# A change to a kernel

A Trainium2 kernel in Tile for eight cores. Each change is traced through the code before it is run; then its result is given, and at the end why.

## The inputs

From the reference program:

~~~python
kernel_name = 'mk_metaformer_d1_conv_nhwc384_1a5eb8'
_drawn_inputs = setup_float32
def setup_float32(seed: int = 0):
    np.random.seed(seed)
    _w = jnp.asarray
    def _rec_inputs():
        import jax
        import jax.numpy as jnp
        _gk = jax.random.key(0)
        x = -0.0005963 + 1.001 * jax.random.normal(jax.random.fold_in(_gk, 1), (8, 32, 32, 384), jnp.float32)
        return x
    x = _rec_inputs()
    def _L0_conv_setup():
        import jax, jax.numpy as jnp
        import numpy as np
        B, H, W, DIM = (8, 32, 32, 384)
        HEAD_DIM = 32
        NUM_HEADS = DIM // HEAD_DIM
        ATTN_DIM = NUM_HEADS * HEAD_DIM
        GP_NUM = 20
        key = jax.random.key(0)
        k1, k2, k3, k4 = jax.random.split(key, 4)
        x = jax.random.normal(k1, (B, H, W, DIM), dtype=jnp.float32)
        W_qkv = jax.random.normal(k2, (DIM, 3 * ATTN_DIM), dtype=jnp.float32) * DIM ** (-0.5)
        gp_w = jax.random.normal(k3, (GP_NUM, DIM), dtype=jnp.float32) * DIM ** (-0.5)
        t_param = jnp.ones((1,), dtype=jnp.float32)
        W_proj = jax.random.normal(k4, (ATTN_DIM, DIM), dtype=jnp.float32) * ATTN_DIM ** (-0.5)
        return {'x': x, 'W_qkv': W_qkv, 'gp_w': gp_w, 't_param': t_param, 'W_proj': W_proj}
    _L0_conv_all = _L0_conv_setup()
    _L0_conv_in = {k: v for k, v in _L0_conv_all.items() if k in ('W_qkv', 'gp_w', 't_param', 'W_proj', )}
    del _L0_conv_all
    def _L0_ffn_setup():
        import jax, jax.numpy as jnp
        import numpy as np
        D_MODEL = 384
        D_FF = 1536
        key = jax.random.key(0)
        k_x, k1, k2, k3, k4 = jax.random.split(key, 5)
        std = 0.02
        return {'x': jax.random.normal(k_x, (16, 2048, D_MODEL), dtype=jnp.float32), 'c_fc_1': std * jax.random.normal(k1, (1536, 32), dtype=jnp.float32), 'c_fc_2': std * jax.random.normal(k2, (1, 12), dtype=jnp.float32), 'c_proj_1': std * jax.random.normal(k3, (32, 1536), dtype=jnp.float32), 'c_proj_2': std * jax.random.normal(k4, (12, 1), dtype=jnp.float32)}
    _L0_ffn_all = _L0_ffn_setup()
    _L0_ffn_in = {k: v for k, v in _L0_ffn_all.items() if k in ('c_fc_1', 'c_fc_2', 'c_proj_1', 'c_proj_2', )}
    del _L0_ffn_all
    return {
        "x": x,
        "L0_conv_W_qkv": _L0_conv_in["W_qkv"],
        "L0_conv_gp_w": _L0_conv_in["gp_w"],
        "L0_conv_t_param": _L0_conv_in["t_param"],
        "L0_conv_W_proj": _L0_conv_in["W_proj"],
        "L0_ffn_c_fc_1": _L0_ffn_in["c_fc_1"],
        "L0_ffn_c_fc_2": _L0_ffn_in["c_fc_2"],
        "L0_ffn_c_proj_1": _L0_ffn_in["c_proj_1"],
        "L0_ffn_c_proj_2": _L0_ffn_in["c_proj_2"],
    }
def setup_float32(seed=0):
    import zlib
    import numpy as np
    out = dict(_drawn_inputs(seed))
    spreads = {}
    factors = {'L0_conv_gp_w': 8.0,
     'L0_ffn_c_fc_1': 8.0,
     'L0_ffn_c_fc_2': 8.0,
     'L0_ffn_c_proj_1': 8.0,
     'L0_ffn_c_proj_2': 8.0}
    for name, (base, spread) in spreads.items():
        noise = np.random.default_rng([zlib.crc32(name.encode()), seed]).standard_normal(out[name].shape)
        drawn = base * np.exp(spread * noise) if base else spread * noise
        out[name] = jnp.asarray(drawn.astype(out[name].dtype))
    for name, factor in factors.items():
        out[name] = (out[name] * factor).astype(out[name].dtype)
    return out
def setup_inputs():
    return {k: jnp.asarray(v).astype(jnp.bfloat16) for k, v in setup_float32(0).items()}
~~~

## The kernel

This version passes the check below.

~~~python
from concourse import bass, mybir
from concourse.masks import make_identity
from concourse.replica_groups import get_cc_xor_peer_info
BF = mybir.dt.bfloat16
F32 = mybir.dt.float32
AF = mybir.ActivationFunctionType
ALU = mybir.AluOpType
AX = mybir.AxisListType
NH = 12
NT = 8
GP = 20
SCALE = 32.0 ** -0.5
LEAD0 = 12
LEAD = 16
RAMP = (1, 9, 17, 25)
EARLY = 8
SEQ = [0, 2, 1, 3, 4, 6, 5, 7, 8, 10, 9, 11]
NDUP = 5
NWARM = 20
NKEEP = 128
PERM = [0, 2, 4, 6, 1, 3, 5, 7]
CHUNKS = [[0], [1], [2, 3], [4, 5], [6, 7]]
def input_shard_spec():
    return {"x": (("core_a", "core_b", "hbm"), None, None, None)}
def kernel(tc, ins, outs):
    nc = tc.nc
    x = ins["x"]
    out = outs[0]
    with tc.sbuf_pool(name="sb", bufs=1) as sb, tc.psum_pool(name="ps", bufs=2) as ps, \
            tc.sbuf_pool(name="wk", bufs=2) as wk:
        epool_cm = tc.sbuf_pool(name="ep", bufs=1)
        ep = epool_cm.__enter__()
        def pst(tag, dt=F32):
            n = 1024 if tag == "g" else 512
            return ps.tile([128, n if dt == F32 else 2 * n], dt, name="ps_" + tag, tag=tag,
                           bufs={"s": 3, "g": 2, "z": 1}[tag])
        xsb = sb.tile([128, NT, 416], BF, name="xsb")
        xv = x[0].rearrange("h w c -> (h w) c").rearrange("(t p) c -> p t c", p=128)
        tp = sb.tile([128, 1], BF, name="tp")
        wx = sb.tile([128, 3, 1184], BF, name="wx")
        gpin = sb.tile([GP, NH, 32], BF, name="gpin")
        wpx = sb.tile([128, 4, 416], BF, name="wpx")
        wpn = sb.tile([128, 3, 416], BF, name="wpn")
        f1 = sb.tile([128, 12, 32], BF, name="f1")
        p1 = sb.tile([32, 1536], BF, name="p1")
        c2 = sb.tile([32, 12], BF, name="c2")
        c2p = sb.tile([128, 12], BF, name="c2p")
        ms = tc.manual_schedule()
        ms.__enter__()
        nc.sync.dma_start(out=xsb[:, 0:2, 0:384], in_=xv[:, 0:2, :])
        nc.scalar.dma_start(out=xsb[:, 2:4, 0:384], in_=xv[:, 2:4, :])
        nc.sync.dma_start(out=xsb[:, 4:6, 0:384], in_=xv[:, 4:6, :])
        nc.scalar.dma_start(out=xsb[:, 6:8, 0:384], in_=xv[:, 6:8, :])
        nc.gpsimd.dma_start(out=tp[:], in_=ins["L0_conv_t_param"][:].unsqueeze(0).broadcast_to([128, 1]))
        nc.scalar.dma_start(out=gpin[:], in_=ins["L0_conv_gp_w"][:, :].flatten().rearrange("(h g d) -> g h d", h=NH, g=GP))
        nc.scalar.dma_start(out=c2[:], in_=ins["L0_ffn_c_fc_2"][:, :].broadcast_to([32, 12]))
        nc.sync.dma_start(out=wx[:, :, 0:1152], in_=ins["L0_conv_W_qkv"].rearrange("(k p) c -> p k c", p=128))
        nc.sync.dma_start(out=c2p[:], in_=ins["L0_ffn_c_proj_2"].rearrange("e o -> o e").broadcast_to([128, 12]))
        nc.sync.dma_start(out=wpn[:, :, 0:384], in_=ins["L0_conv_W_proj"].rearrange("(k p) c -> p k c", p=128))
        def late_loads():
            for q in range(4):
                nc.sync.dma_start(out=wpx[32 * q:32 * q + 32, :, 0:384],
                                  in_=ins["L0_conv_W_proj"][256:384, :].rearrange("(h d) c -> d h c", d=32))
            nc.sync.dma_start(out=f1[:], in_=ins["L0_ffn_c_fc_1"].rearrange("(i p) j -> p i j", p=128))
            nc.sync.dma_start(out=p1[:], in_=ins["L0_ffn_c_proj_1"][:, :])
        ident = sb.tile([128, 128], BF, name="ident")
        make_identity(nc, ident[:])
        mhalf = sb.tile([128, 4], F32, name="mhalf")
        nc.gpsimd.memset(mhalf[:], -0.5)
        mone = sb.tile([128, 4], F32, name="mone")
        nc.gpsimd.memset(mone[:], -1.0)
        ones = sb.tile([128, 32], BF, name="ones")
        nc.vector.memset(ones[:], 1.0)
        bd = sb.tile([128, 3, 4, GP], BF, name="bd")
        nc.vector.memset(bd[:], 0.0)
        gwt = sb.tile([128, NT, NH, 32], BF, name="gwt")
        nc.gpsimd.memset(gwt[:, :, :, GP:32], 0.0)
        gwzt = ep.tile([128, 2, 2, NT, 64], BF, name="gwzt")
        nc.vector.memset(gwzt[:], 0.0)
        epst = sb.tile([128, 1], F32, name="epst")
        nc.vector.memset(epst[:], 1e-6)
        tf = sb.tile([128, 4], F32, name="tf")
        rt = sb.tile([128, 1], F32, name="rt")
        dummy = sb.tile([128, 1], F32, name="dummy")
        nc.scalar.activation(tf[:, 0:1], tp[:], AF.Abs)
        nc.scalar.activation(tf[:, 1:2], tf[:, 0:1], AF.Exp, scale=-1.0)
        nc.scalar.activation(tf[:, 1:2], tf[:, 1:2], AF.Ln, bias=1.0)
        nc.scalar.activation(tf[:, 2:3], tp[:], AF.Relu)
        wz = ep.tile([128, 512], BF, name="wz")
        nc.vector.memset(wz[:], 0.0)
        pw = pst("g")
        def warm(n):
            for i in range(n):
                nc.tensor.matmul(pw[:, 0:512], lhsT=wz[:, 0:128], rhs=wz[:], start=True, stop=True)
        warm(NWARM)
        def warm_z(n):
            p = pst("z")
            for i in range(n):
                nc.tensor.matmul(p[:], lhsT=wz[:, 0:128], rhs=wz[:], start=True, stop=True)
        K1 = sb.tile([32, 32, 12], BF, name="K1")
        K2 = sb.tile([128, 32, 12], BF, name="K2")
        cs = sb.tile([32, 1], F32, name="cs")
        BDP = {}
        def make_bd(part):
            if part == 0:
                pg = BDP["p"] = pst("z", BF)
                for Q in range(3):
                    nc.tensor.transpose(pg[:, Q * 32:Q * 32 + GP],
                                        gpin[:, 4 * Q:4 * Q + 4, :].rearrange("g h d -> g (h d)"), ident[0:GP, 0:GP])
                return
            pg = BDP["p"]
            for j in range(4):
                r = slice(32 * j, 32 * j + 32)
                nc.vector.tensor_copy(bd[r, :, j, :], pg[r, 0:96].rearrange("p (q g) -> p q g", q=3)[:, :, 0:GP])
        def make_k():
            nc.vector.reduce_sum(cs[:], c2[:], axis=AX.X)
            nc.vector.tensor_scalar(cs[:], cs[:], 1.0 / 384.0, None, ALU.mult)
            nc.vector.tensor_scalar(K1[:], K1[:], cs[:], None, ALU.subtract)
        def make_m():
            pm = pst("z", BF)
            for kc in range(3):
                nc.tensor.transpose(pm[:, kc * 32:kc * 32 + 32],
                                    K1[:].rearrange("p j e -> p (j e)")[:, kc * 128:kc * 128 + 128], ident[0:32, 0:32])
            nc.vector.tensor_copy(wx[:, :, 1152:1184], pm[:, 0:96].rearrange("p (k j) -> p k j", k=3))
        mv = sb.tile([128, NT, 2], F32, name="mv")
        rstd = sb.tile([128, NT], F32, name="rstd")
        std = sb.tile([128, NT], F32, name="std")
        xh = sb.tile([128, NT, 384], BF, name="xh")
        xT = sb.tile([128, 3, 1024], BF, name="xT")
        pT = [pst("s", BF) for _ in range(3)]
        def l_stats(t):
            st = wk.tile([128, 6], F32, name="st", bufs=8)
            nc.vector.bn_stats(st[:], xsb[:, t, 0:384])
            return st
        def l_norm(t):
            nc.vector.tensor_scalar(xh[:, t, :], xsb[:, t, 0:384], mv[:, t, 0:1], rstd[:, t:t + 1], ALU.subtract, ALU.mult)
            for kc in range(3):
                nc.tensor.transpose(pT[kc][:, t * 128:(t + 1) * 128], xh[:, t, kc * 128:(kc + 1) * 128], ident[:])
        def l_rstd(a):
            nc.gpsimd.tensor_scalar(rstd[:, a], mv[:, a, 1], 1e-6, None, ALU.add)
            nc.gpsimd.tensor_tensor(rstd[:, a], rstd[:, a], mhalf[:, 0:4], ALU.pow)
        make_bd(0)
        sts = [l_stats(t) for t in range(4)]
        for t in range(4):
            nc.vector.bn_aggr(mv[:, t, :], sts[t][:])
        l_rstd(slice(0, 4))
        sts = [l_stats(t) for t in range(4, 8)]
        for t in range(4):
            nc.vector.bn_aggr(mv[:, 4 + t, :], sts[t][:])
        l_rstd(slice(4, 8))
        nc.gpsimd.affine_select(out=K1[:], in_=c2[:].unsqueeze(1).to_broadcast([32, 32, 12]), pattern=[[-1, 32], [0, 12]],
                                compare_op=ALU.is_equal, fill=0.0, base=0, channel_multiplier=1)
        for t in range(4):
            l_norm(t)
        make_bd(1)
        for t in range(4, 8):
            l_norm(t)
        warm(5)
        nc.scalar.activation(dummy[:], tf[:, 2:3], AF.Exp, scale=-1.0)
        nc.vector.tensor_copy(xT[:, 0, :], pT[0][:])
        nc.scalar.copy(xT[:, 1, :], pT[1][:])
        nc.vector.tensor_copy(xT[:, 2, :], pT[2][:])
        qkT = sb.tile([128, 3328], F32, name="qkT", tag="big", bufs=1)
        qkv_ = qkT[:].bitcast(BF)[:, 0:6144].rearrange("p (q w n) -> p q w n", q=3, w=2)
        qkR = ep.tile([128, 3, 2, 1024], BF, name="qkR")
        def rot_qk(Q):
            for a, b in ((0, 64), (64, 0)):
                nc.sync.dma_start(out=qkR[a:a + 64, Q, :, :], in_=qkv_[b:b + 64, Q, :, :])
        def qk_half(Q, w, half, tag, eng, p=None, po=0):
            if p is None:
                p = pst(tag)
            for kc in range(3):
                nc.tensor.matmul(p[:, po:po + 512], lhsT=wx[:, kc, w * 384 + Q * 128:w * 384 + Q * 128 + 128],
                                 rhs=xT[:, kc, half * 512:half * 512 + 512], start=(kc == 0), stop=(kc == 2))
            d = qkv_[:, Q, w, half * 512:half * 512 + 512]
            if eng == "a":
                nc.scalar.copy(d, p[:, po:po + 512])
            elif eng == "v":
                nc.vector.tensor_copy(d, p[:, po:po + 512])
        def qk_chunk(Q, w, c8):
            p = pst("s")
            for kc in range(3):
                nc.tensor.matmul(p[:, 0:128], lhsT=wx[:, kc, w * 384 + Q * 128:w * 384 + Q * 128 + 128],
                                 rhs=xT[:, kc, c8 * 128:c8 * 128 + 128], start=(kc == 0), stop=(kc == 2))
            nc.scalar.copy(qkv_[:, Q, w, c8 * 128:c8 * 128 + 128], p[:, 0:128])
        E = {}
        Z = {}
        GT = {}
        GZ = {}
        D = {}
        PVP = {}
        VV = {}
        nrm = sb.tile([128, 2, NH * NT], F32, name="nrm")
        rz = nrm[:, 0, :].rearrange("p (h t) -> p h t", h=NH)
        gwT = sb.tile([128, 3, 1024], BF, name="gwT")
        gwR = ep.tile([128, 3, 1024], BF, name="gwR")
        vsb = sb.tile([128, NT, 384], BF, name="vsb")
        outT = sb.tile([128, NH, 256], BF, name="outT")
        def s_half(h, mt, half):
            Q, j = divmod(SEQ[h], 4)
            src = qkv_
            if half == 0:
                E[h, mt] = ep.tile([128, 1024], BF, name="E", tag="E", bufs=29)
            elif h > 0 or mt >= NDUP:
                j = (j + 2) % 4
                src = qkR
            r = slice(32 * j, 32 * j + 32)
            p = pst("s")
            nc.tensor.matmul(p[:], lhsT=src[r, Q, 1, mt * 128:mt * 128 + 128],
                             rhs=src[r, Q, 0, half * 512:half * 512 + 512], start=True, stop=True)
            nc.scalar.activation(E[h, mt][:, half * 512:half * 512 + 512], p[:], AF.Exp, scale=SCALE)
        ZP = {}
        def zp_bank(w):
            if w not in ZP:
                ZP[w] = pst("z")
            return ZP[w]
        FRESH = {}
        def fresh(w):
            f = FRESH.setdefault(w, True)
            FRESH[w] = False
            return f
        def keep_warm(w, n):
            st = FRESH.get(w, True)
            nc.tensor.matmul(zp_bank(w)[:, 0:n], lhsT=wz[:, 0:128], rhs=wz[:, 0:n], start=st, stop=True,
                             skip_group_check=True)
        def z_part(h, mt):
            z = zp_bank(h - 2)
            st = fresh(h - 2)
            for nt in range(NT):
                nc.tensor.matmul(z[:, 256 + nt * 32:288 + nt * 32], lhsT=E[h, mt][:, nt * 128:nt * 128 + 128], rhs=ones[:],
                                 start=(st and nt == 0), stop=(mt == NT - 1), skip_group_check=True)
        def gz_buf(h):
            return gwzt[:, SEQ[h] % 2, (h // 4 * 2 + h % 2) % 2]
        def z_rec(h):
            nc.vector.reciprocal(rz[:, h, :], zp_bank(h - 2)[:, 256:512].rearrange("p (t c) -> p t c", c=32)[:, :, 0])
            o = 32 * (SEQ[h] % 2)
            nc.gpsimd.tensor_tensor(gz_buf(h)[:, :, o:o + GP], gwt[:, :, SEQ[h], 0:GP],
                                    rz[:, h, :].unsqueeze(2).to_broadcast([128, NT, GP]), ALU.mult)
        def z_tr(h, eng="a"):
            p = pst("s", BF)
            hi = SEQ[h] % 4 // 2
            for u in range(4):
                for half in range(2):
                    r = 64 * ((hi + half) % 2)
                    nc.tensor.transpose(p[r:r + 64, u * 128:u * 128 + 128], gz_buf(h)[:, 4 * half + u, :], ident[:],
                                        tile_position=(0, r))
            GT[h] = ep.tile([128, 512], BF, name="gzT", bufs=2)
            if eng == "a":
                nc.scalar.copy(GT[h][:], p[:, 0:512])
            else:
                nc.vector.tensor_copy(GT[h][:], p[:, 0:512])
        def g_half(h, mt, half):
            Q, j = divmod(SEQ[h], 4)
            src = gwT
            if half == 0:
                GZ[h, mt] = pst("g")
            else:
                j = (j + 2) % 4
                src = gwR
            r = slice(32 * j, 32 * j + 32)
            nc.tensor.matmul(GZ[h, mt][:, half * 512:half * 512 + 512], lhsT=src[r, Q, mt * 128:mt * 128 + 128],
                             rhs=GT[h][r, :], start=True, stop=True)
        def ttr(h, mt):
            if mt == 0:
                D[h] = wk.tile([128, NT], F32, name="D", bufs=3)
            e = E[h, mt]
            nc.vector.tensor_tensor_reduce(out=e[:], in0=GZ[h, mt][:], in1=e[:], scale=1.0, scalar=1e-8, op0=ALU.mult,
                                           op1=ALU.add, accum_out=D[h][:, mt:mt + 1])
        def vprep(h, a, b):
            rd = wk.tile([128, NT], F32, name="rd", bufs=3)
            n = b - a
            nc.gpsimd.tensor_tensor(rd[:, 0:n], D[h][:, a:b], mone[:, 0:n], ALU.pow)
            vv = wk.tile([128, 4, 32], BF, name="vv", bufs=3)
            nc.gpsimd.tensor_tensor(vv[:, 0:n, :], vsb[:, a:b, 32 * SEQ[h]:32 * SEQ[h] + 32],
                                    rd[:, 0:n].unsqueeze(2).to_broadcast([128, n, 32]), ALU.mult)
            for m in range(a, b):
                VV[h, m] = vv[:, m - a, :]
        def pv(h, mt):
            z = zp_bank(h)
            st = fresh(h)
            for q in range(4):
                nc.tensor.matmul(z[32 * q:32 * q + 32, 0:256], lhsT=VV[h, mt],
                                 rhs=E[h, mt][:, q * 256:q * 256 + 256], start=st, stop=(mt == NT - 1),
                                 tile_position=(0, 32 * q), skip_group_check=True)
        def pv_evac(h):
            nc.scalar.copy(outT[:, SEQ[h], :], zp_bank(h)[:, 0:256])
        LGE = {}
        def lg_part(Q, half, p=None, po=0, part=3):
            if p is None:
                p = pst("s")
            for u in range(4 if part & 1 else 0):
                t = 4 * half + u
                nc.tensor.matmul(p[:, po + u * 80:po + u * 80 + 80], lhsT=qkv_[:, Q, 0, t * 128:t * 128 + 128],
                                 rhs=bd[:, Q, :, :].rearrange("p j g -> p (j g)"), start=True, stop=True,
                                 skip_group_check=True)
            if not part & 2:
                return
            lg = wk.tile([128, 16, GP], BF, name="lge")
            nc.scalar.activation(lg[:].rearrange("p a g -> p (a g)"), p[:, po:po + 320], AF.Exp, scale=rt[:])
            LGE[Q, half] = lg
        gsum = nrm[:, 1, :].rearrange("p (q f a) -> p q f a", q=3, f=2)
        def lg_norm(Q, half):
            lg = LGE[Q, half]
            s = gsum[:, Q, half, :]
            nc.vector.reduce_sum(s, lg[:], axis=AX.X)
            nc.vector.reciprocal(s, s)
            nc.gpsimd.tensor_tensor(gwt[:, 4 * half:4 * half + 4, 4 * Q:4 * Q + 4, 0:GP],
                                    lg[:].rearrange("p (t j) g -> p t j g", t=4),
                                    s.rearrange("p (t j) -> p t j", t=4).unsqueeze(3).to_broadcast([128, 4, 4, GP]), ALU.mult)
        def lg_tr(Q, eng):
            p = pst("s", BF)
            for t in range(NT):
                nc.tensor.transpose(p[:, t * 128:t * 128 + 128],
                                    gwt[:, t, 4 * Q:4 * Q + 4, :].rearrange("p j g -> p (j g)"), ident[:])
            if eng == "a":
                nc.scalar.copy(gwT[:, Q, :], p[:])
            else:
                nc.vector.tensor_copy(gwT[:, Q, :], p[:])
            for a, b in ((0, 64), (64, 0)):
                nc.sync.dma_start(out=gwR[a:a + 64, Q, :], in_=gwT[b:b + 64, Q, :])
        nc.vector.tensor_tensor(tf[:, 1:2], tf[:, 1:2], tf[:, 2:3], ALU.add)
        nc.vector.reciprocal(rt[:], tf[:, 1:2])
        nc.vector.scalar_tensor_tensor(std[:], mv[:, :, 1], 1e-6, rstd[:], ALU.add, ALU.mult)
        make_k()
        pq = pst("g")
        pk = pst("g")
        qk_half(0, 0, 0, None, "a", pq, 0)
        qk_half(0, 1, 0, None, "v", pk, 0)
        qk_half(0, 0, 1, None, "a", pq, 512)
        qk_half(0, 1, 1, None, "v", pk, 512)
        rot_qk(0)
        late_loads()
        make_m()
        warm_z(3)
        FV = {}
        def f_v(t):
            u = t % 2
            if u == 0:
                FV["p"] = pst("g")
            p = FV["p"]
            for kc in range(3):
                nc.tensor.matmul(p[:, u * 512:u * 512 + 416], lhsT=xT[:, kc, t * 128:t * 128 + 128],
                                 rhs=wx[:, kc, 768:1184], start=(kc == 0), stop=(kc == 2))
            if u == 1:
                pv3 = p[:].rearrange("p (u c) -> p u c", u=2)
                nc.vector.tensor_copy(vsb[:, t - 1:t + 1, :], pv3[:, :, 0:384])
                for v in range(2):
                    nc.vector.tensor_scalar(xsb[:, t - 1 + v, 384:416], pv3[:, v, 384:416], std[:, t - 1 + v:t + v], None,
                                            ALU.mult)
        def f_lg():
            p = pst("g")
            for part in (1, 2):
                for half in range(2):
                    lg_part(0, half, p, 512 * half, part)
        def f_qk(Q, w, half):
            if half == 0:
                FV["qk"] = pst("g")
            p = FV["qk"]
            qk_half(Q, w, half, None, None, p, 512 * half)
            if half == 1:
                nc.vector.tensor_copy(qkv_[:, Q, w, :], p[:])
        fill = {0: [(f_v, 0)], 1: [(f_v, 1)], 2: [(f_lg,)], 3: [(f_v, 2), (lg_norm, 0, 0)], 4: [(f_v, 3), (lg_norm, 0, 1)],
                5: [(f_qk, 1, 0, 0)], 6: [(f_qk, 1, 0, 1), (lg_tr, 0, "v")], 7: [(f_v, 4)], 8: [(f_v, 5)],
                9: [(z_rec, 0), (f_qk, 1, 1, 0)], 10: [(z_tr, 0, "v"), (f_qk, 1, 1, 1), (rot_qk, 1), (f_v, 6)], 11: [(f_v, 7)]}
        for e in range(LEAD0):
            s_half(*divmod(e, NT), 0)
            s_half(*divmod(e, NT), 1)
            if e >= 2 and e - 2 < NT:
                z_part(0, e - 2)
            for f, *ar in fill.get(e, []):
                f(*ar)
        f1T = sb.tile([64, 6, 128], BF, name="f1T")
        p1T = sb.tile([128, 12, 32], BF, name="p1T")
        WPT = wk.tile([128, 3, 384], BF, name="wpT", bufs=1)
        def x_f1():
            p = pst("s", BF)
            for k in range(6):
                nc.tensor.transpose(p[0:64, k * 128:k * 128 + 128], f1[:, 2 * k:2 * k + 2, :].rearrange("p i j -> p (i j)"),
                                    ident[:])
            nc.scalar.copy(f1T[:].rearrange("p k i -> p (k i)"), p[0:64, 0:768])
        def x_p1():
            p = pst("s", BF)
            for i in range(12):
                nc.tensor.transpose(p[:, i * 32:i * 32 + 32], p1[:, i * 128:i * 128 + 128], ident[0:32, 0:32])
            nc.scalar.copy(p1T[:].rearrange("p i j -> p (i j)"), p[:, 0:384])
        def x_wpt(kc):
            p = pst("s", BF)
            for Q in range(3):
                nc.tensor.transpose(p[:, Q * 128:Q * 128 + 128], wpn[:, Q, kc * 128:kc * 128 + 128], ident[:])
            nc.scalar.copy(WPT[:, kc, :], p[:, 0:384])
        def x_wpm():
            p = pst("s")
            for Q in range(2):
                for kc in range(3):
                    nc.tensor.matmul(p[:, Q * 32:Q * 32 + 32], lhsT=WPT[:, kc, 128 * Q:128 * Q + 128], rhs=wx[:, kc, 1152:1184],
                                     start=(Q == 0 and kc == 0), stop=(kc == 2), skip_group_check=True)
            for h in range(4):
                for kc in range(3):
                    for q in range(4):
                        nc.tensor.matmul(p[32 * q:32 * q + 32, 64 + h * 32:96 + h * 32],
                                         lhsT=WPT[:, kc, 256 + 32 * h:288 + 32 * h], rhs=wx[:, kc, 1152:1184],
                                         start=False, stop=(kc == 2), tile_position=(0, 32 * q), skip_group_check=True)
            nc.scalar.copy(wpn[:, 0:2, 384:416], p[:, 0:64].rearrange("p (h j) -> p h j", h=2))
            nc.scalar.copy(wpx[:, :, 384:416], p[:, 64:192].rearrange("p (h j) -> p h j", h=4))
        def x_k2():
            for r in range(4):
                rr = slice(32 * r, 32 * r + 32)
                nc.gpsimd.affine_select(out=K2[rr], in_=c2p[rr].unsqueeze(1).to_broadcast([32, 32, 12]),
                                        pattern=[[-1, 32], [0, 12]], compare_op=ALU.is_equal, fill=0.0, base=0,
                                        channel_multiplier=1)
        t32 = {}
        def x_gelu_table():
            nc.scalar.activation(dummy[:], tf[:, 2:3], AF.Gelu)
        outN = sb.tile([128, 2, 4, 256], BF, name="outN")
        PA = {}
        def x_nat(h):
            Q, j = divmod(SEQ[h], 4)
            for q in range(4):
                nc.sync.dma_start(out=outN[32 * j:32 * j + 32, Q, q, :], in_=outT[32 * q:32 * q + 32, SEQ[h], :])
        def x_proj(t):
            if not t32:
                t32["t"] = sb.tile([128, 3328], F32, name="t32", tag="big", bufs=1)
            p = pst("s")
            for Q in range(2):
                nc.tensor.matmul(p[:, 0:416], lhsT=outN[:, Q, t // 2, (t % 2) * 128:(t % 2) * 128 + 128],
                                 rhs=wpn[:, Q, :], start=(Q == 0), stop=False, skip_group_check=True)
            nc.tensor.matmul(p[:, 0:416], lhsT=ident[:], rhs=xsb[:, t, :], start=False, stop=True, skip_group_check=True)
            nc.scalar.copy(t32["t"][:, t * 416:t * 416 + 416], p[:, 0:416])
        okb = sb.tile([128, 2, 2 * NH * NT], BF, name="okb")
        fsum = sb.tile([1, 1], F32, name="fsum")
        flag = sb.tile([1, 1], mybir.dt.int32, name="flag")
        COND = {}
        def x_range():
            n = nrm[:].rearrange("p a b -> p (a b)")
            nc.gpsimd.tensor_scalar(okb[:, 0, :], n, 2.0 ** -60, None, ALU.is_ge)
            nc.gpsimd.tensor_scalar(okb[:, 1, :], n, 2.0 ** 60, None, ALU.is_le)
            nc.gpsimd.tensor_tensor(okb[:, 0, :], okb[:, 0, :], okb[:, 1, :], ALU.mult)
        def x_flag():
            p = pst("s")
            nc.tensor.matmul(p[0:1, 0:2 * NH * NT], lhsT=ones[:, 0:1], rhs=okb[:, 0, :], start=True, stop=True)
            nc.vector.reduce_sum(fsum[:], p[0:1, 0:2 * NH * NT], axis=AX.X)
            nc.vector.tensor_scalar(flag[:], fsum[:], 128.0 * 2 * NH * NT - 0.5, None, ALU.is_lt)
        def x_cond():
            COND["v"] = nc.values_load(flag[0:1, 0:1],
                                       skip_runtime_bounds_check_because="only a branch condition, never an address")
        extras = {}
        def add(s, f, *a):
            extras.setdefault(s, []).append((f, a))
        for w in range(2):
            for c8 in range(8):
                add(24 + 8 * w + c8, qk_chunk, 2, w, c8)
        add(17, lg_part, 1, 0)
        add(19, lg_part, 1, 1)
        add(20, lg_norm, 1, 0)
        add(21, lg_norm, 1, 1)
        add(24, lg_tr, 1, "v")
        add(39, rot_qk, 2)
        add(41, lg_part, 2, 0)
        add(43, lg_part, 2, 1)
        add(44, lg_norm, 2, 0)
        add(45, lg_norm, 2, 1)
        add(49, lg_tr, 2, "v")
        add(47, x_k2)
        add(52, x_f1)
        add(54, x_p1)
        add(57, x_wpt, 0)
        add(59, x_wpt, 1)
        add(61, x_wpt, 2)
        add(65, x_wpm)
        add(84, x_gelu_table)
        for k in range(4):
            add(88 + 2 * k, x_proj, PERM[k])
        add(86, x_range)
        add(88, x_flag)
        add(91, x_cond)
        NS = NH * NT
        emitted = LEAD0
        hdone = 2 * LEAD0
        zdone = NT - 1
        later = {}
        pvq = {}
        win = {"w": -1, "open": 0, "z": [(1, m) for m in range(NT) if 8 + m > zdone], "p": []}
        def at(s, f, *a):
            later.setdefault(s, []).append((f, a))
        def run(fl):
            for f, a in fl:
                f(*a)
        def window(s, mid):
            w = win["w"]
            if w >= NH or s < win["open"]:
                run(mid)
                return
            zav = [u for u in win["z"] if 8 * u[0] + u[1] <= emitted - 2 or emitted == NS]
            pav = [u for u in win["p"] if pvq.get(u, 1000) <= s]
            rem = len(win["z"]) + len(win["p"])
            left = max(1, 8 * w + 10 - s + 1)
            n = max(2, -(-rem // left)) if w < NH - 1 else 4
            if w < 0:
                n = 3
            first, second = (zav, pav) if len(win["z"]) >= len(win["p"]) else (pav, zav)
            if len(first) < 2 <= len(second):
                first, second = second, first
            take = (first + second)[:n]
            for u in [u for u in take if u in zav]:
                z_part(*u)
                win["z"].remove(u)
            run(mid)
            if take:
                keep_warm(w, NKEEP)
            for u in [u for u in take if u in pav]:
                pv(*u)
                win["p"].remove(u)
            if not win["z"] and not win["p"]:
                if w >= 0:
                    pv_evac(w)
                    if w < 8:
                        at(s + 1, x_nat, w)
                if w + 2 < NH:
                    at(s + 1, z_rec, w + 2)
                    at(s + 2, z_tr, w + 2)
                win["w"] = w = w + 1
                win["open"] = s + 2 if w < NH - 1 else s + 1
                win["z"] = [(w + 2, m) for m in range(NT)] if w + 2 < NH else []
                win["p"] = [(w, m) for m in range(NT)] if w < NH else []
        if True:
            for s in range(NS + 6):
                if s >= NS and win["w"] >= NH:
                    break
                want = min(2 * NS, 2 * (LEAD0 + s + 1) + sum(s >= r for r in RAMP))
                es = list(range(hdone, want))
                hdone = max(hdone, want)
                emitted = hdone // 2
                ev = later.pop(s, [])
                if s < NS:
                    h, mt = divmod(s, NT)
                    for half in range(2):
                        g_half(h, mt, half)
                for e in es:
                    s_half(*divmod(e // 2, NT), e % 2)
                run([x for x in ev if x[0] is z_rec])
                run([x for x in ev if x[0] is z_tr])
                if s < NS:
                    ttr(h, mt)
                    if mt % 2 == 1:
                        vprep(h, mt - 1, mt + 1)
                        for m in (mt - 1, mt):
                            pvq[h, m] = s + (3 if s < NS - 3 else 2)
                window(s, [x for x in ev if x[0] not in (z_rec, z_tr)] + extras.pop(s, []))
        assert not later and not extras, (later, extras)
        epool_cm.__exit__(None, None, None)
        tl = tc.sbuf_pool(name="tl", bufs=1)
        tl_ = tl.__enter__()
        def slow_head(sp, h, oner, gws, gp0):
            r = slice(0, 32)
            r1 = slice(0, 1)
            wst = sp.tile([128, 3, 2, 32], BF, name="wst")
            for w in range(2):
                nc.sync.dma_start(out=wst[:, :, w, :], in_=wx[:, :, bass.ds(h * 32 + w * 384, 32)])
            vst = sp.tile([128, NT, 32], BF, name="vst")
            nc.sync.dma_start(out=vst[:], in_=vsb[:, :, bass.ds(h * 32, 32)])
            gph = sp.tile([32, GP], BF, name="gph")
            nc.sync.dma_start(out=gph[:], in_=gp0[:, bass.ds(h * GP, GP)])
            sqk = sp.tile([32, 2, 1024], BF, name="sqk")
            for w in range(2):
                for half in range(2):
                    p = pst("s")
                    for kc in range(3):
                        nc.tensor.matmul(p[0:32, :], lhsT=wst[:, kc, w, :], rhs=xT[:, kc, half * 512:half * 512 + 512],
                                         start=(kc == 0), stop=(kc == 2))
                    nc.scalar.copy(sqk[:, w, half * 512:half * 512 + 512], p[0:32, :])
            mx = sp.tile([128, NT], F32, name="mx")
            mxb = sp.tile([128, NT], BF, name="mxb")
            for t in range(NT):
                p = pst("g")
                for half in range(2):
                    nc.tensor.matmul(p[:, half * 512:half * 512 + 512], lhsT=sqk[r, 0, t * 128:t * 128 + 128],
                                     rhs=sqk[r, 1, half * 512:half * 512 + 512], start=True, stop=True)
                nc.vector.reduce_max(mx[:, t:t + 1], p[:], axis=AX.X)
            nc.vector.tensor_scalar(mxb[:], mx[:], -1.0, None, ALU.mult)
            p = pst("s", BF)
            for t in range(NT):
                nc.tensor.transpose(p[0:1, t * 128:t * 128 + 128], mxb[:, t:t + 1], ident[:])
            row = sp.tile([1, 1024], BF, name="row")
            nc.scalar.copy(row[:], p[0:1, :])
            e = sp.tile([128, NT, 1024], BF, name="es")
            for mt in range(NT):
                for half in range(2):
                    hs = slice(half * 512, half * 512 + 512)
                    p = pst("s")
                    nc.tensor.matmul(p[:], lhsT=sqk[r, 1, mt * 128:mt * 128 + 128], rhs=sqk[r, 0, hs], start=True, stop=False)
                    nc.tensor.matmul(p[:], lhsT=oner[r1, :], rhs=row[r1, hs], start=False, stop=True)
                    nc.scalar.activation(e[:, mt, hs], p[:], AF.Exp, scale=SCALE)
            z = pst("z")
            for mt in range(NT):
                for nt in range(NT):
                    nc.tensor.matmul(z[:, nt * 32:nt * 32 + 32], lhsT=e[:, mt, nt * 128:nt * 128 + 128], rhs=ones[:],
                                     start=(mt == 0 and nt == 0), stop=(mt == NT - 1), skip_group_check=True)
            rzs = sp.tile([128, NT], F32, name="rzs")
            nc.vector.reciprocal(rzs[:], z[:, 0:256].rearrange("p (t c) -> p t c", c=32)[:, :, 0])
            p = pst("s")
            for t in range(NT):
                nc.tensor.matmul(p[:, t * GP:t * GP + GP], lhsT=sqk[:, 0, t * 128:t * 128 + 128], rhs=gph[:],
                                 start=(t == 0), stop=True, skip_group_check=True)
            pg = p[:, 0:NT * GP].rearrange("p (t g) -> p t g", t=NT)
            mg = sp.tile([128, 2, NT], F32, name="mg")
            lgs = sp.tile([128, NT, GP], F32, name="lgs")
            nc.vector.reduce_max(mg[:, 0, :], pg, axis=AX.X)
            nc.vector.tensor_tensor(lgs[:], pg, mg[:, 0, :].unsqueeze(2).to_broadcast([128, NT, GP]), ALU.subtract)
            nc.scalar.activation(lgs[:], lgs[:], AF.Exp, scale=rt[:])
            nc.vector.reduce_sum(mg[:, 1, :], lgs[:], axis=AX.X)
            nc.vector.reciprocal(mg[:, 1, :], mg[:, 1, :])
            nc.vector.tensor_tensor(gws[:, 0, :, 0:GP], lgs[:], mg[:, 1, :].unsqueeze(2).to_broadcast([128, NT, GP]), ALU.mult)
            nc.vector.tensor_tensor(gws[:, 1, :, 0:GP], gws[:, 0, :, 0:GP], rzs[:].unsqueeze(2).to_broadcast([128, NT, GP]),
                                    ALU.mult)
            gT = sp.tile([32, 2, 1024], BF, name="gT")
            for w in range(2):
                p = pst("s", BF)
                for t in range(NT):
                    nc.tensor.transpose(p[0:32, t * 128:t * 128 + 128], gws[:, w, t, :], ident[:])
                nc.scalar.copy(gT[:, w, :], p[0:32, :])
            d = sp.tile([128, 2, NT], F32, name="ds")
            for mt in range(NT):
                p = pst("g")
                for half in range(2):
                    nc.tensor.matmul(p[:, half * 512:half * 512 + 512], lhsT=gT[:, 0, mt * 128:mt * 128 + 128],
                                     rhs=gT[:, 1, half * 512:half * 512 + 512], start=True, stop=True)
                nc.vector.tensor_tensor_reduce(out=e[:, mt, :], in0=p[:], in1=e[:, mt, :], scale=1.0, scalar=1e-8,
                                               op0=ALU.mult, op1=ALU.add, accum_out=d[:, 0, mt:mt + 1])
            nc.vector.reciprocal(d[:, 1, :], d[:, 0, :])
            vs = sp.tile([128, NT, 32], BF, name="vs")
            nc.vector.tensor_tensor(vs[:], vst[:], d[:, 1, :].unsqueeze(2).to_broadcast([128, NT, 32]),
                                    ALU.mult)
            z = pst("z")
            for mt in range(NT):
                for q in range(4):
                    nc.tensor.matmul(z[32 * q:32 * q + 32, 0:256], lhsT=vs[:, mt, :], rhs=e[:, mt, q * 256:q * 256 + 256],
                                     start=(mt == 0), stop=(mt == NT - 1), tile_position=(0, 32 * q), skip_group_check=True)
            nc.scalar.copy(outT[:, bass.ds(h, 1), :].rearrange("p a n -> p (a n)"), z[:, 0:256])
        with tc.If(COND["v"] != 0):
            with tc.sbuf_pool(name="slow", bufs=1) as sp:
                oner = sp.tile([1, 128], BF, name="oner")
                nc.vector.memset(oner[:], 1.0)
                gws = sp.tile([128, 2, NT, 32], BF, name="gws")
                nc.vector.memset(gws[:], 0.0)
                gp0 = sp.tile([32, NH * GP], BF, name="gp0")
                for j in range(4):
                    nc.sync.dma_start(out=gp0[:].rearrange("p (q j g) -> p q j g", q=3, j=4)[:, :, j, :],
                                      in_=bd[32 * j:32 * j + 32, :, j, :])
                with tc.For_i(0, NH, 1) as h:
                    slow_head(sp, h, oner, gws, gp0)
                for h in range(8):
                    x_nat(h)
                for k in range(4):
                    x_proj(PERM[k])
                x_gelu_table()
        tt = t32["t"]
        mv2 = sb.tile([128, NT, 2], F32, name="mv2")
        rs2 = sb.tile([128, NT], F32, name="rs2")
        yb = sb.tile([128, NT, 2, 32], BF, name="yb")
        yT = sb.tile([64, 1024], BF, name="yT")
        zT = sb.tile([128, 1024], BF, name="zT")
        osb = xh
        outg = tl_.tile([128, 8, NT, 384], BF, name="outg")
        PP = {}
        def t_proj(ks, banks):
            if ks[0] >= 4:
                for k, bk in zip(ks, banks):
                    t = PERM[k]
                    nc.tensor.matmul(bk, lhsT=ident[:], rhs=xsb[:, t, :], start=True, stop=False, skip_group_check=True)
                    for Q in range(2):
                        nc.tensor.matmul(bk, lhsT=outN[:, Q, t // 2, (t % 2) * 128:(t % 2) * 128 + 128],
                                         rhs=wpn[:, Q, :], start=False, stop=False, skip_group_check=True)
            for h in range(EARLY, NH):
                for k, bk in zip(ks, banks):
                    t = PERM[k]
                    q = t // 2
                    nc.tensor.matmul(bk, lhsT=outT[32 * q:32 * q + 32, SEQ[h], (t % 2) * 128:(t % 2) * 128 + 128],
                                     rhs=wpx[32 * q:32 * q + 32, SEQ[h] - 8, :], start=(h == EARLY and ks[0] < 4),
                                     stop=(h == NH - 1), skip_group_check=True)
            for k, bk in zip(ks, banks):
                PP[k] = bk
        def tvw(k):
            t = PERM[k]
            return tt[:, t * 416:t * 416 + 416]
        def t_add(k):
            if k < 4:
                nc.vector.tensor_tensor(tvw(k), PP[k], tvw(k), ALU.add)
            else:
                nc.scalar.copy(tvw(k), PP[k])
        def t_bn(k):
            st = wk.tile([128, 6], F32, name="st", bufs=8)
            nc.vector.bn_stats(st[:], tvw(k)[:, 0:384])
            nc.vector.bn_aggr(mv2[:, k, :], st[:])
        def t_stat(ks):
            for k in ks:
                t_bn(k)
            a = slice(ks[0], ks[-1] + 1)
            nc.gpsimd.tensor_scalar(rs2[:, a], mv2[:, a, 1], 1e-5, None, ALU.add)
            nc.gpsimd.tensor_tensor(rs2[:, a], rs2[:, a], mhalf[:, 0:len(ks)], ALU.pow)
        I32 = mybir.dt.int32
        nw = sb.tile([128, 3, NT], F32, name="nw")
        def t_rsqrt(a, b):
            v, hv, t, y = nw[:, 0, a:b], nw[:, 1, a:b], nw[:, 2, a:b], rs2[:, a:b]
            nc.vector.tensor_scalar(v, mv2[:, a:b, 1], 1e-5, None, ALU.add)
            nc.vector.tensor_scalar(hv, v, -0.5, None, ALU.mult)
            nc.vector.tensor_scalar(y.bitcast(I32), v.bitcast(I32), 1, None, ALU.logical_shift_right)
            nc.vector.tensor_scalar(y.bitcast(I32), y.bitcast(I32), -1, 0x5F3759DF, ALU.mult, ALU.add)
            for _ in range(3):
                nc.vector.tensor_tensor(t, y, y, ALU.mult)
                nc.vector.tensor_tensor(t, t, hv, ALU.mult)
                nc.vector.scalar_tensor_tensor(y, t, 1.5, y, ALU.add, ALU.mult)
        def t_y(ks):
            py = pst("s", BF)
            n = len(ks) * 128
            for i, k in enumerate(ks):
                nc.vector.tensor_scalar(yb[:, k, :, :], tvw(k)[:, 384:416].unsqueeze(1).to_broadcast([128, 2, 32]),
                                        rs2[:, k:k + 1], None, ALU.mult)
                nc.tensor.transpose(py[0:64, i * 128:i * 128 + 128], yb[:, k, :, :].rearrange("p r j -> p (r j)"), ident[:])
            nc.vector.tensor_copy(yT[:, ks[0] * 128:ks[0] * 128 + n], py[0:64, 0:n])
        FP = {}
        def f_first(ks, u):
            n = len(ks) * 128
            cc_ = slice(ks[0] * 128, ks[0] * 128 + n)
            nb = 3 if len(ks) == 1 else 2
            p = pst("g")
            for b in range(nb):
                for r in range(2):
                    nc.tensor.matmul(p[:, r * 512 + b * n:r * 512 + b * n + n],
                                     lhsT=f1T[32 * r:32 * r + 32, nb * u + b, :], rhs=yT[32 * r:32 * r + 32, cc_],
                                     start=True, stop=True, skip_group_check=True)
            hT = wk.tile([128, 2, 512], BF, name="hT", bufs=3)
            nc.scalar.activation(hT[:, :, 0:nb * n], p[:].rearrange("p (r x) -> p r x", r=2)[:, :, 0:nb * n], AF.Gelu)
            FP[ks[0], u] = hT
        def f_second(ks, u):
            n = len(ks) * 128
            nb = 3 if len(ks) == 1 else 2
            hT = FP.pop((ks[0], u))
            if u == 0:
                FP[ks[0]] = pst("s")
            pz = FP[ks[0]]
            for b in range(nb):
                for r in range(2):
                    cnt = 2 * (nb * u + b) + r
                    w = cnt % 4
                    nc.tensor.matmul(pz[32 * w:32 * w + 32, 0:n], lhsT=p1T[:, cnt, :],
                                     rhs=hT[:, r, b * n:b * n + n], start=(cnt < 4), stop=(cnt >= 8),
                                     tile_position=(0, 32 * w), skip_group_check=True)
        def f_out(ks):
            n = len(ks) * 128
            nc.vector.tensor_copy(zT[:, ks[0] * 128:ks[0] * 128 + n], FP[ks[0]][:, 0:n])
            for k in ks:
                po = pst("z" if k % 2 else "s")
                nc.tensor.matmul(po[:, 0:384], lhsT=zT[:, k * 128:k * 128 + 128], rhs=K2[:].rearrange("p j e -> p (j e)"),
                                 start=True, stop=True)
                nc.vector.tensor_tensor(osb[:, k, :], po[:, 0:384], tvw(k)[:, 0:384], ALU.add)
        C0, C1, C2, C3, C4 = CHUNKS
        pa, pb = pst("g"), pst("g")
        t_proj((0, 1, 2, 3), [pa[:, 0:416], pa[:, 512:928], pb[:, 0:416], pb[:, 512:928]])
        t_proj((4, 5), [pst("s")[:, 0:416], pst("s")[:, 0:416]])
        t_add(0)
        t_stat([0])
        t_add(1)
        t_stat([1])
        t_add(4)
        t_add(5)
        t_y(C0)
        t_add(2)
        f_first(C0, 0)
        t_add(3)
        f_first(C0, 1)
        t_y(C1)
        t_bn(2)
        t_bn(3)
        f_second(C0, 0)
        f_first(C1, 0)
        f_second(C0, 1)
        f_out(C0)
        t_rsqrt(2, 4)
        f_first(C1, 1)
        f_second(C1, 0)
        t_y(C2)
        f_second(C1, 1)
        f_out(C1)
        f_first(C2, 0)
        f_first(C2, 1)
        t_bn(4)
        t_bn(5)
        t_proj((6,), [pst("s")[:, 0:416]])
        f_second(C2, 0)
        f_first(C2, 2)
        t_rsqrt(4, 6)
        t_y(C3)
        t_add(6)
        t_proj((7,), [pst("z")[:, 0:416]])
        t_add(7)
        f_second(C2, 1)
        f_first(C3, 0)
        f_second(C2, 2)
        f_out(C2)
        t_bn(6)
        t_bn(7)
        f_first(C3, 1)
        f_second(C3, 0)
        t_rsqrt(6, 8)
        f_first(C3, 2)
        f_second(C3, 1)
        t_y(C4)
        f_first(C4, 0)
        f_second(C3, 2)
        f_out(C3)
        f_first(C4, 1)
        f_second(C4, 0)
        f_first(C4, 2)
        f_second(C4, 1)
        f_second(C4, 2)
        f_out(C4)
        ms.__exit__(None, None, None)
        ov = out.rearrange("b h w c -> b (h w) c").rearrange("b (q two p) c -> b p two q c", p=128, two=2)
        with tc.collective(replica_groups=[list(range(8))], shared_outs=[outg[:]], sems=NT) as cc:
            for arm in tc.SwitchCoreId([mybir.EngineType.Pool, mybir.EngineType.SP]):
                rank = arm.logical % 8
                if rank == 0:
                    cc.wait_entry_barrier(synchronizes=[])
                    for k in range(NT):
                        inc = 0
                        for r in range(1, 8):
                            me = get_cc_xor_peer_info(arm.logical ^ r, r, node_id_4=arm.node_id_4)
                            inc += bin(me.peer_dma_mask).count("1")
                        for ko in ([0, 1] if k == 0 else [k + 1] if k < NT - 1 else []):
                            nc.sync.dma_start(out=ov[0, :, ko // 4, ko % 4, :], in_=osb[:, ko, :])
                        cc.wait_inc(cc.sems[k], inc, acquire=[outg[:, r, k, :] for r in range(1, 8)])
                        nc.sync.dma_start(out=ov[1:8, :, k // 4, k % 4, :].rearrange("b p c -> p b c"), in_=outg[:, 1:8, k, :])
                else:
                    peer = get_cc_xor_peer_info(arm.logical, rank, node_id_4=arm.node_id_4)
                    for k in range(NT):
                        cc.remote_dma(outg[:, rank, k, :], osb[:, k, :], remote_sem=cc.sems[k], pid=peer.peer_pid,
                                      routing_id=peer.peer_routing_id, dma_engine_mask=peer.peer_dma_mask)
        tl.__exit__(None, None, None)
~~~

## The check

Each version is built for the chip and then run in the instruction-level simulator with its race detector on. The run must end, and the outputs must be finite and agree with the reference within bounds. A version can fail by a data race, a semaphore race, a deadlock, NaN or inf, wrong values, a read of memory that it has not written, or a refusal by the build. The simulator fills memory that was never written with NaN and refuses most reads of bytes that still belong to an earlier tile. Tile gives a tile its slot at its first write; tiles of one tag take their slots in the order in which the code first writes them, while other ready work may be reordered; a deadlock over slots is found when the kernel is built. The race detector takes semaphore waits and drains, with what follows from them, as order. Queue order serves between TensorE's matmuls and transposes, except in the row-tile case below; on another engine it does not order a compute instruction's write after an earlier compute instruction's read, whatever the distance. It also counts as data races, when nothing orders them, two engines on one PSUM bank and 32-partition quadrant, reads included; two matmuls from different row tiles of one tiling mode into one bank and quadrant; and two Pool instructions in which different Q7 cores both read or both write the same 16 partitions, the cores being counted from each operand's start partition. A wait on an engine's compute instruction covers its earlier compute instructions. Most reads of SBUF or PSUM bytes last written under another tensor's name are refused, padding included.

## Change 1, to the kernel above

~~~diff
--- before.py
+++ after.py
@@ -662,15 +662,15 @@
         osb = xh
         outg = tl_.tile([128, 8, NT, 384], BF, name="outg")
         PP = {}
-        def t_proj(ks, banks):
-            if ks[0] >= 4:
+        def t_proj(ks, banks, part=3):
+            if ks[0] >= 4 and part & 1:
                 for k, bk in zip(ks, banks):
                     t = PERM[k]
                     nc.tensor.matmul(bk, lhsT=ident[:], rhs=xsb[:, t, :], start=True, stop=False, skip_group_check=True)
                     for Q in range(2):
                         nc.tensor.matmul(bk, lhsT=outN[:, Q, t // 2, (t % 2) * 128:(t % 2) * 128 + 128],
                                          rhs=wpn[:, Q, :], start=False, stop=False, skip_group_check=True)
-            for h in range(EARLY, NH):
+            for h in range(EARLY, NH) if part & 2 else ():
                 for k, bk in zip(ks, banks):
                     t = PERM[k]
                     q = t // 2
@@ -709,14 +709,16 @@
                 nc.vector.tensor_tensor(t, y, y, ALU.mult)
                 nc.vector.tensor_tensor(t, t, hv, ALU.mult)
                 nc.vector.scalar_tensor_tensor(y, t, 1.5, y, ALU.add, ALU.mult)
-        def t_y(ks):
-            py = pst("s", BF)
-            n = len(ks) * 128
+        PY = {}
+        def t_ya(ks):
+            py = PY[ks[0]] = pst("s", BF)
             for i, k in enumerate(ks):
                 nc.vector.tensor_scalar(yb[:, k, :, :], tvw(k)[:, 384:416].unsqueeze(1).to_broadcast([128, 2, 32]),
                                         rs2[:, k:k + 1], None, ALU.mult)
                 nc.tensor.transpose(py[0:64, i * 128:i * 128 + 128], yb[:, k, :, :].rearrange("p r j -> p (r j)"), ident[:])
-            nc.vector.tensor_copy(yT[:, ks[0] * 128:ks[0] * 128 + n], py[0:64, 0:n])
+        def t_yb(ks):
+            n = len(ks) * 128
+            nc.vector.tensor_copy(yT[:, ks[0] * 128:ks[0] * 128 + n], PY[ks[0]][0:64, 0:n])
         FP = {}
         def f_first(ks, u):
             n = len(ks) * 128
@@ -745,11 +747,11 @@
                     nc.tensor.matmul(pz[32 * w:32 * w + 32, 0:n], lhsT=p1T[:, cnt, :],
                                      rhs=hT[:, r, b * n:b * n + n], start=(cnt < 4), stop=(cnt >= 8),
                                      tile_position=(0, 32 * w), skip_group_check=True)
-        def f_out(ks):
+        def f_out(ks, tag=None):
             n = len(ks) * 128
             nc.vector.tensor_copy(zT[:, ks[0] * 128:ks[0] * 128 + n], FP[ks[0]][:, 0:n])
             for k in ks:
-                po = pst("z" if k % 2 else "s")
+                po = pst(tag or ("z" if k % 2 else "s"))
                 nc.tensor.matmul(po[:, 0:384], lhsT=zT[:, k * 128:k * 128 + 128], rhs=K2[:].rearrange("p j e -> p (j e)"),
                                  start=True, stop=True)
                 nc.vector.tensor_tensor(osb[:, k, :], po[:, 0:384], tvw(k)[:, 0:384], ALU.add)
@@ -763,48 +765,53 @@
         t_stat([1])
         t_add(4)
         t_add(5)
-        t_y(C0)
+        t_ya(C0)
         t_add(2)
+        t_yb(C0)
         f_first(C0, 0)
+        t_stat([2])
+        t_ya(C1)
         t_add(3)
         f_first(C0, 1)
-        t_y(C1)
-        t_bn(2)
-        t_bn(3)
+        t_yb(C1)
+        t_stat([3])
         f_second(C0, 0)
         f_first(C1, 0)
         f_second(C0, 1)
+        t_bn(4)
         f_out(C0)
-        t_rsqrt(2, 4)
         f_first(C1, 1)
+        b67 = [pst("z")[:, 0:416], pst("s")[:, 0:416]]
+        t_proj((6, 7), b67, 1)
+        t_ya(C2)
+        t_yb(C2)
+        t_bn(5)
+        f_first(C2, 0)
         f_second(C1, 0)
-        t_y(C2)
         f_second(C1, 1)
-        f_out(C1)
-        f_first(C2, 0)
+        t_proj((6, 7), b67, 2)
+        t_rsqrt(4, 6)
+        f_out(C1, "s")
+        t_add(6)
+        t_add(7)
+        t_ya(C3)
         f_first(C2, 1)
-        t_bn(4)
-        t_bn(5)
-        t_proj((6,), [pst("s")[:, 0:416]])
+        t_yb(C3)
         f_second(C2, 0)
+        t_bn(6)
+        t_bn(7)
         f_first(C2, 2)
-        t_rsqrt(4, 6)
-        t_y(C3)
-        t_add(6)
-        t_proj((7,), [pst("z")[:, 0:416]])
-        t_add(7)
         f_second(C2, 1)
         f_first(C3, 0)
         f_second(C2, 2)
         f_out(C2)
-        t_bn(6)
-        t_bn(7)
+        t_rsqrt(6, 8)
         f_first(C3, 1)
         f_second(C3, 0)
-        t_rsqrt(6, 8)
+        t_ya(C4)
+        t_yb(C4)
         f_first(C3, 2)
         f_second(C3, 1)
-        t_y(C4)
         f_first(C4, 0)
         f_second(C3, 2)
         f_out(C3)
~~~

### Trace

1. Hunks, in order.
- `t_proj` gains `part`: bit 1 is the ident/outN half, bit 2 the `outT` half. It touches the banks passed in.
- `t_y` splits into `t_ya` (s tile `py`, `yb`, transposes) and `t_yb` (copy to `yT`), joined through the new dict `PY`.
- `f_out` gains `tag`, choosing the PSUM tag of `po`.
- The call order of the tail changes. `t_stat([2])` and `t_stat([3])` replace `t_rsqrt(2, 4)`. `b67` holds a z tile for k=6 and an s tile for k=7 across two `t_proj` calls. `f_out(C1, "s")` leaves z alone.

2. Does `t_proj` with the default still do what it did? 3 & 1 and 3 & 2 are both nonzero, so `(0,1,2,3)` and `(4,5)` emit the same matmuls. `for h in range(EARLY, NH) if part & 2 else ():` parses as a conditional iterable. With part 1 the h loop is empty; `PP[6]` and `PP[7]` are merely set early. `t_add(6)` and `t_add(7)` come after part 2, so they depend on the last matmuls. Same code, same default meaning.

3. Does accumulation survive the split? Part 1 for k=6: ident with `start=True`, then two outN matmuls with `start=False`, over columns 0:416. k=7 does the same in its own bank. Part 2 has `start=(h == EARLY and ks[0] < 4)`, which is False for ks[0]=6, so it adds. The Trainium skill's PSUM page says a first matmul clears the bits of its whole 2 KiB bank in the quadrants it writes. So what else writes those banks between the parts? `t_ya(C2)`, `f_first(C2, 0)` and `f_second(C1, ·)` write s, g and s tiles of their own. Two live tiles never share a bank, and nothing takes z there. The sums survive.

4. Row tiles in part 2: k=6 has `t = PERM[6] = 5`, q=2, rows 64:96; k=7 has t=7, q=3, rows 96:128. The loop alternates k6, k7 for h=8, 9, 10, 11. Rows 64 always go to the z bank and rows 96 always to the s bank. No bank receives two different row tiles. The full-array matmuls before them are another tiling mode, and queue order serves there. `wpx[32*q:...]` and `outT[32*q:...]` start on the same partition. No conflict.

5. The s slots (three: A, B, C), by first write:
- k4 A and k5 B, freed by `t_add(4)`, `t_add(5)`.
- py0 C, freed by `t_yb(C0)`.
- py1 takes A; freed by `t_yb(C1)`.
- FP[0] takes B; freed by the `zT` copy in `f_out(C0)`.
- po0 takes C; freed by the osb add.
- k7 takes A, held until `t_add(7)`.
- py2 takes B, freed by `t_yb(C2)`.
- FP[1] takes C, freed by the `zT` copy in `f_out(C1)`.
- po1, now tag "s": B is already free.

Could po1 be tied to A instead? Then its matmul would wait for `t_add(7)`, an ACT copy written later. That copy needs only part 2, which precedes po1 on TensorE, and on ACT only the Gelu of `f_first(C2, 0)` stands before it, whose matmuls are also earlier. Neither waits on po1, so no cycle forms in the engine queues under either choice.

6. Onward: py3 comes after `t_add(7)`, and FP[1] and py2 are gone. FP[2] is first written after `t_yb(C3)`; po2 follows the zT copy. FP[4], then py4 with `t_yb(C4)` directly behind, then po4, FP[6], po6: at most two are held at a time. In particular py4 alongside FP[4] needs po2 freed, by a DVE add emitted in `f_out(C2)` earlier. No shortage.

7. z slot (one): k6 is first written in part 1, after the earlier z tiles' readers. `t_add(6)` frees it; the next z is po3 in `f_out(C2)`, later. Had `f_out(C1)` kept its default, k=1 would have asked for z; but z would also only wait for `t_add(6)`. The "s" argument sidesteps that.

8. g slots (two): pa is free after `t_add(1)`, pb after `t_add(3)`. `f_first(C0, 0)` takes pa's slot; `f_first(C0, 1)` stands after `t_add(3)`. From there each g tile is freed by its own Gelu. `t_stat([2])` and `t_ya(C1)` between them read `tt`, not g.

9. `hT`, bufs=3: outstanding sets by hand. (C0,0),(C0,1); after `f_second(C0, 0)` comes (C1,0); after `f_second(C0, 1)` comes (C1,1), then (C2,0). That is C1,0, C1,1 and C2,0: exactly three, and the next call, `f_second(C1, 0)`, frees one. (C2,1) follows both C1 seconds. (C2,2) follows `f_second(C2, 0)`. Near the end, (C4,0) comes with C3,2 outstanding, and later orders stay at two. Fits.

10. Is every rs2 column written before its read? rs2[0] and rs2[1] come from `t_stat`, unchanged. rs2[2]: `t_add(2)`, `t_stat([2])`, then `t_ya(C2)` much later. rs2[3]: `t_add(3)`, `t_stat([3])`, before `t_ya(C2)`. rs2[4:6]: `t_bn(4)` before `f_out(C0)`, `t_bn(5)` before `f_first(C2, 0)`, `t_rsqrt(4, 6)`, then `t_ya(C3)`. rs2[6:8]: `t_add(6)`, `t_add(7)`, `t_bn(6)`, `t_bn(7)`, `t_rsqrt(6, 8)`, then `t_ya(C4)`. The suspicion was that `t_ya(C2)` stands ahead of `t_rsqrt(4, 6)`; C2 is [2, 3], so it does not use those columns.

11. `t_stat([2])` on Pool: `mv2[:, 2:3, 1]` is [128, 1], `mhalf[:, 0:1]` matches. SBUF operands only, all from partition 0, so each core keeps its own 16 partitions. The epsilon 1e-5 is the same in both routes; values agree. The handover from DVE to Pool and back carries Tile's semaphores.

12. `yT` before use: `t_yb(C0)` before `f_first(C0, 0)`; `t_yb(C1)` before `f_first(C1, 0)`; `t_yb(C2)` before `f_first(C2, 0)`; `t_yb(C3)` before `f_first(C3, 0)`; `t_yb(C4)` before `f_first(C4, 0)`. `PY` keys are 0, 1, 2, 4, 6, distinct, and n is recomputed in `t_yb`. The copy reads `0:64, 0:n`, which the transposes wrote in full.

13. Bank conflicts: `t_add(2)` now runs between the py0 transposes and their copy, reading pb's first bank while TensorE writes an s bank and later pa's slot. Different banks. `t_add(6)` on ACT reads z, and `f_out(C1)` writes s. The matmul-to-copy edges are true dependencies.

14. osb columns 0..7 are still each written once, from `f_out` over C0..C4; `f_second` counts per chunk are complete (two for C0 and C1, three for C2, C3, C4). The collective is unchanged and sees the same tiles.

15. Weighing: the riskiest access is the k=7 accumulator held in an s slot while `f_out(C1, "s")` takes another; `t_yb(C2)` freeing py2 closes it, and a wait on `t_add(7)` would be acyclic anyway. The split accumulation is closed by the separate z and s banks of `b67`. No fault was found; the forecast is that the version passes.

Verdict before the run: it passes the check (chance of passing: 90 in 100).

### Result

The version passed the check.

## Why change 1 passed

A near version deadlocked:

~~~text
concourse.bass_interp.DeadlockException: Deadlock detected!
Tile ps_z_3927 (needed by I-3931, InstMatmult from kernel.py::669) is waiting for a slot of tag 'z' of pool 'ps' (bufs=1); all of that tag's slots are held by ps_z_3926.
If the tiles on a line above must be live at the same time, raise bufs= for their tag or give some of them another tag.
Core 0, ins I-3932, InstMatmult from kernel.py::671 deadlocked waiting for instruction I-3931, InstMatmult from kernel.py::669 to start in instruction I-3932
Core 0, ins I-3933, InstMatmult from kernel.py::671 deadlocked waiting for instruction I-3932, InstMatmult from kernel.py::671 to start in instruction I-3933
[cut]
~~~

From that version to this one:

~~~diff
--- before.py
+++ after.py
@@ -782,5 +782,5 @@
         f_out(C0)
         f_first(C1, 1)
-        b67 = [pst("z")[:, 0:416], pst("z")[:, 0:416]]
+        b67 = [pst("z")[:, 0:416], pst("s")[:, 0:416]]
         t_proj((6, 7), b67, 1)
         t_ya(C2)
~~~

It holds because the two accumulators open between the halves of `t_proj((6, 7), ...)` lie in different tags: `b67 = [pst("z")[:, 0:416], pst("s")[:, 0:416]]`.

Tag z has one slot. Part 1 writes k=6 first, so its tile takes that slot. The slot comes back only after `t_add(6)`, which reads the sum that `t_proj((6, 7), b67, 2)` completes. Those part 2 matmuls stand after k=7's part 1 matmuls in the code's TensorE order.

The near version gave k=7 z as well. Its message says that `ps_z_3927`, needed by I-3931, waits while `ps_z_3926` holds all slots of tag z. Lines 669 and 671 are the ident and outN matmuls of part 1, whose loop writes k=6 first, and only k=6 and k=7 pass z banks to them, so these tiles are k=7 and k=6. I-3932 then waits for I-3931, and I-3933 for I-3932. The matmuls that would let k=6 be released are queued behind the one that waits, which is a cycle.

In the passing line k=7 takes an s slot instead. Three exist; k=4, k=5, py0 and py1 have readers already written, and FP[0] and po0 need nothing from k=7. The deciding rule, all slots of a tag held by a tile that must stay live, comes from the message; `"z": 1` is in the code. Nothing reached a chip.

The trace in hindsight. Steps 3, 5 and 7 together decided it: one accumulator in z and one in s, both held over the two parts, with z given back by `t_add(6)` and s counted through its three slots.

Step 5 has a false clause: "on ACT only the Gelu of `f_first(C2, 0)` stands before it". `t_add(6)` is also a `nc.scalar.copy` and stands directly before `t_add(7)`. It reads k=6, completed in part 2, so the conclusion holds.

Step 6 has a false clause too: "py4 alongside FP[4] needs po2 freed". With three s slots FP[4], py4 and po2 fit together; the tile that must have been freed is FP[2], by the `zT` copy in `f_out(C2)`. That copy is written earlier, so there is still no shortage.

Step 7 tested a z request by `f_out(C1)`, which this version does not make, and did not ask about k=7 in z, the case that deadlocked.

The pass bears out the conclusion of steps 5 to 9 that no tag runs into a deadlock over slots; it does not confirm each count in them.

To carry over. When a change splits an accumulation so that several PSUM tiles stay open between its halves, count per tag how many are held before the first one's reader can run, and compare with that tag's `bufs`, following the TensorE order in which they are first written.
